# Rescheduling of the next group's front steps (norm, transposes, QK and V projections) inside the FFN back phase

A Trainium2 kernel in raw Bass, reviewed for correctness before it was run.

## The reference

~~~python
import numpy as np
import jax
import jax.numpy as jnp
def _softmax(x, axis=-1):
    return jax.nn.softmax(x, axis=axis)
def _gelu(x):
    return jax.nn.gelu(x, approximate=True)
def _silu(x):
    return jax.nn.silu(x)
def _sigmoid(x):
    return jax.nn.sigmoid(x)
def _layernorm(x, axis=-1, eps=1e-05):
    m = jnp.mean(x, axis=axis, keepdims=True)
    v = jnp.var(x, axis=axis, keepdims=True)
    return (x - m) / jnp.sqrt(v + eps)
def _scatter_add(tgt, idx, src, axis=0):
    return tgt.at[idx].add(src)
def _segment_sum(src, seg, n):
    return jax.ops.segment_sum(src, seg, n)
kernel_name = 'mk_vit_tower_cls_d1_tok_img1024_r4_9d7a92'
def setup_inputs(seed: int=0):
    np.random.seed(seed)
    _w = jnp.asarray
    def _rec_inputs():
        import jax
        import jax.numpy as jnp
        _rk = jax.random.key(seed)
        x = -0.00016672 + 0.999947 * jax.random.normal(jax.random.fold_in(_rk, 1), (64, 96, 96, 3), jnp.float32)
        cls_tok = 0.02 * jax.random.normal(jax.random.fold_in(_rk, 5), (1, 1, 256), jnp.float32)
        return (x, cls_tok)
    x, cls_tok = _rec_inputs()
    def _L0_tok_setup():
        import jax, jax.numpy as jnp
        import numpy as np
        P = 16
        E = 256
        def patchify(images, patch_size):
            B, H, W, C = images.shape
            hp, wp = (H // patch_size, W // patch_size)
            x = images.reshape(B, hp, patch_size, wp, patch_size, C)
            x = x.transpose(0, 1, 3, 2, 4, 5)
            return x.reshape(B, hp * wp, patch_size * patch_size * C)
        key = jax.random.key(seed)
        k_img, k_w, k_b, k_pos = jax.random.split(key, 4)
        B, H, W, C = (64, 96, 96, 3)
        patch_dim = P * P * C
        patch_count = H // P * (W // P)
        images = jax.random.normal(k_img, (B, H, W, C), dtype=jnp.float32)
        W_proj = jax.random.normal(k_w, (E, patch_dim), dtype=jnp.float32) * patch_dim ** (-0.5)
        b_proj = jax.random.normal(k_b, (E,), dtype=jnp.float32) * 0.02
        pos_emb = jax.random.normal(k_pos, (patch_count, E), dtype=jnp.float32) * 0.02
        return {'images': images, 'W_proj': W_proj, 'b_proj': b_proj, 'pos_emb': pos_emb}
    _L0_tok_all = _L0_tok_setup()
    _L0_tok_in = {k: v for k, v in _L0_tok_all.items() if k in ('W_proj', 'b_proj', 'pos_emb')}
    del _L0_tok_all
    def _L0_attn_setup():
        import jax, jax.numpy as jnp
        import numpy as np
        from math import sqrt
        EMBED = 256
        HEADS = 16
        key = jax.random.key(seed)
        k1, k2, k3, k4, k5 = jax.random.split(key, 5)
        x = jax.random.normal(k1, (2, 512, EMBED), dtype=jnp.float32)
        s = 1.0 / sqrt(EMBED)
        W_qkv = jax.random.normal(k2, (EMBED, 3 * EMBED), dtype=jnp.float32) * s
        b_qkv = jax.random.normal(k3, (3 * EMBED,), dtype=jnp.float32) * 0.01
        W_out = jax.random.normal(k4, (EMBED, EMBED), dtype=jnp.float32) * s
        b_out = jax.random.normal(k5, (EMBED,), dtype=jnp.float32) * 0.01
        return {'x': x, 'W_qkv': W_qkv, 'b_qkv': b_qkv, 'W_out': W_out, 'b_out': b_out}
    _L0_attn_all = _L0_attn_setup()
    _L0_attn_in = {k: v for k, v in _L0_attn_all.items() if k in ('W_qkv', 'b_qkv', 'W_out', 'b_out')}
    del _L0_attn_all
    def _L0_ffn_setup():
        import jax, jax.numpy as jnp
        import numpy as np
        B, S, D_MODEL, D_HIDDEN = (4, 512, 256, 1024)
        def act_quant(x):
            scale = 127.0 / jnp.clip(jnp.max(jnp.abs(x), axis=-1, keepdims=True), 1e-05)
            return jnp.clip(jnp.round(x * scale), -128, 127) / scale
        def weight_quant(w):
            scale = 1.0 / jnp.clip(jnp.mean(jnp.abs(w)), 1e-05)
            return jnp.clip(jnp.round(w * scale), -1, 1) / scale
        def bit_linear(x, w):
            xq = x + jax.lax.stop_gradient(act_quant(x) - x)
            wq = w + jax.lax.stop_gradient(weight_quant(w) - w)
            return jnp.einsum('bsd,hd->bsh', xq, wq)
        def depthwise_conv1d(x_bcl, w, b):
            y = jax.lax.conv_general_dilated(x_bcl, w, window_strides=(1,), padding=[(1, 1)], dimension_numbers=('NCH', 'OIH', 'NCH'), feature_group_count=x_bcl.shape[1])
            return y + b[None, :, None]
        key = jax.random.key(seed)
        ks = jax.random.split(key, 5)
        lim1 = 1.0 / np.sqrt(D_MODEL)
        lim2 = 1.0 / np.sqrt(D_HIDDEN)
        limc = 1.0 / np.sqrt(3.0)
        return {'x': jax.random.normal(ks[0], (B, S, D_MODEL), dtype=jnp.float32), 'w1': jax.random.uniform(ks[1], (D_HIDDEN, D_MODEL), jnp.float32, -lim1, lim1), 'conv_w': jax.random.uniform(ks[2], (D_HIDDEN, 1, 3), jnp.float32, -limc, limc), 'conv_b': jax.random.uniform(ks[3], (D_HIDDEN,), jnp.float32, -limc, limc), 'w2': jax.random.uniform(ks[4], (D_MODEL, D_HIDDEN), jnp.float32, -lim2, lim2)}
    _L0_ffn_all = _L0_ffn_setup()
    _L0_ffn_in = {k: v for k, v in _L0_ffn_all.items() if k in ('w1', 'conv_w', 'conv_b', 'w2')}
    del _L0_ffn_all
    return {'x': x, 'cls_tok': cls_tok, 'L0_tok_W_proj': _L0_tok_in['W_proj'], 'L0_tok_b_proj': _L0_tok_in['b_proj'], 'L0_tok_pos_emb': _L0_tok_in['pos_emb'], 'L0_attn_W_qkv': _L0_attn_in['W_qkv'], 'L0_attn_b_qkv': _L0_attn_in['b_qkv'], 'L0_attn_W_out': _L0_attn_in['W_out'], 'L0_attn_b_out': _L0_attn_in['b_out'], 'L0_ffn_w1': _L0_ffn_in['w1'], 'L0_ffn_conv_w': _L0_ffn_in['conv_w'], 'L0_ffn_conv_b': _L0_ffn_in['conv_b'], 'L0_ffn_w2': _L0_ffn_in['w2']}
def reference(x, cls_tok, L0_tok_W_proj, L0_tok_b_proj, L0_tok_pos_emb, L0_attn_W_qkv, L0_attn_b_qkv, L0_attn_W_out, L0_attn_b_out, L0_ffn_w1, L0_ffn_conv_w, L0_ffn_conv_b, L0_ffn_w2):
    import jax
    import jax.numpy as jnp
    def _L0_tok_ref(images, W_proj, b_proj, pos_emb):
        import jax, jax.numpy as jnp
        import numpy as np
        P = 16
        E = 256
        def patchify(images, patch_size):
            B, H, W, C = images.shape
            hp, wp = (H // patch_size, W // patch_size)
            x = images.reshape(B, hp, patch_size, wp, patch_size, C)
            x = x.transpose(0, 1, 3, 2, 4, 5)
            return x.reshape(B, hp * wp, patch_size * patch_size * C)
        patches = patchify(images, P)
        out = jnp.einsum('bnd,ed->bne', patches, W_proj) + b_proj + pos_emb[None, :, :]
        return out
    def _L0_attn_ref(x, W_qkv, b_qkv, W_out, b_out):
        import jax, jax.numpy as jnp
        import numpy as np
        from math import sqrt
        EMBED = 256
        HEADS = 16
        B, N, E = x.shape
        H = HEADS
        d = E // H
        qkv = x @ W_qkv + b_qkv
        q, k, v = jnp.split(qkv, 3, axis=2)
        q = q.reshape(B, N, H, d)
        k = k.reshape(B, N, H, d)
        v = v.reshape(B, N, H, d)
        energy = jnp.einsum('bqhe,bkhe->bqhk', q, k)
        attn = jax.nn.softmax(energy, axis=-1) / sqrt(E)
        out = jnp.einsum('bihv,bvhd->bihd', attn, v)
        out = out.reshape(B, N, E)
        return out @ W_out + b_out
    def _L0_ffn_ref(x, w1, conv_w, conv_b, w2):
        import jax, jax.numpy as jnp
        import numpy as np
        B, S, D_MODEL, D_HIDDEN = (4, 512, 256, 1024)
        def act_quant(x):
            scale = 127.0 / jnp.clip(jnp.max(jnp.abs(x), axis=-1, keepdims=True), 1e-05)
            return jnp.clip(jnp.round(x * scale), -128, 127) / scale
        def weight_quant(w):
            scale = 1.0 / jnp.clip(jnp.mean(jnp.abs(w)), 1e-05)
            return jnp.clip(jnp.round(w * scale), -1, 1) / scale
        def bit_linear(x, w):
            xq = x + jax.lax.stop_gradient(act_quant(x) - x)
            wq = w + jax.lax.stop_gradient(weight_quant(w) - w)
            return jnp.einsum('bsd,hd->bsh', xq, wq)
        def depthwise_conv1d(x_bcl, w, b):
            y = jax.lax.conv_general_dilated(x_bcl, w, window_strides=(1,), padding=[(1, 1)], dimension_numbers=('NCH', 'OIH', 'NCH'), feature_group_count=x_bcl.shape[1])
            return y + b[None, :, None]
        h = bit_linear(x, w1)
        h = depthwise_conv1d(h.transpose(0, 2, 1), conv_w, conv_b)
        h = h.transpose(0, 2, 1)
        h = jax.nn.silu(h)
        return bit_linear(h, w2)
    h = _L0_tok_ref(x, L0_tok_W_proj, L0_tok_b_proj, L0_tok_pos_emb)
    h = jnp.concatenate([jnp.broadcast_to(cls_tok, (h.shape[0], 1, h.shape[2])), h], axis=1)
    h = h + _L0_attn_ref(_layernorm(h, axis=-1), L0_attn_W_qkv, L0_attn_b_qkv, L0_attn_W_out, L0_attn_b_out)
    h = h + _L0_ffn_ref(_layernorm(h, axis=-1), L0_ffn_w1, L0_ffn_conv_w, L0_ffn_conv_b, L0_ffn_w2)
    return h
_drawn_inputs = setup_inputs
def setup_inputs(seed=0):
    import zlib
    import numpy as np
    out = dict(_drawn_inputs(seed))
    spreads = {}
    factors = {'cls_tok': 12.337,
     'L0_tok_b_proj': 2.752,
     'L0_tok_pos_emb': 2.821,
     'L0_attn_b_qkv': 47.333,
     'L0_attn_b_out': 5.674}
    for name, (base, spread) in spreads.items():
        noise = np.random.default_rng([zlib.crc32(name.encode()), seed]).standard_normal(out[name].shape)
        drawn = base * np.exp(spread * noise) if base else spread * noise
        out[name] = jnp.asarray(drawn.astype(out[name].dtype))
    for name, factor in factors.items():
        out[name] = (out[name] * factor).astype(out[name].dtype)
    return out
~~~

## The kernel before

This version passed the check below.

Parts that the change does not touch are left out, as marked.

~~~python
from contextlib import ExitStack
import numpy as np
import concourse.bass as bass
from concourse import mybir
F32 = mybir.dt.float32
BF16 = mybir.dt.bfloat16
ALU = mybir.AluOpType
ACT = mybir.ActivationFunctionType
AX = mybir.AxisListType
IMAGES, SIDE, CHANNELS = 64, 96, 3
PATCH = 16
GRID = SIDE // PATCH
TOKENS = GRID * GRID + 1
E = 256
HEADS = 16
DH = E // HEADS
HIDDEN = 1024
PATCH_DIM = PATCH * PATCH * CHANNELS
STRIP = PATCH * CHANNELS
LN_EPS = 1e-5
QUANT_EPS = 1e-5
QUANT_MAX = 127.0
ATTN_SCALE = E ** -0.5
ROUND = 12582912.0
P = 128
GI = 16
GROUPS = IMAGES // GI
GT = GI * TOKENS
HALF = GT // 2
HI = GI // 2
TILES = -(-GT // P)
ROWS = [min(P, GT - t * P) for t in range(TILES)]
BAND = GI * GRID
PC = PATCH_DIM // P
EC = E // P
HC = HIDDEN // P
PAIRS = GI // 2
SPAN = 64 + TOKENS
HH = HEADS // 2
TRI = 3
TK = TRI * TOKENS
NTRI = -(-HEADS // TRI)
DV = DH + 1
PITCH = TOKENS + 1
BANK = 512
XFILLS = 2 * PC
SIDE_POOL = (0, 2, 4, 6)
ROUND_ACT, ROUND_POOL = (1, 3, 5), (2, 4)
RING, HS_RING = 4, 3
QFILLS = 8
C_ID, C_ONE = 0, P
C_SUM = 2 * P
C_ALL = C_SUM + HEADS
# ... lines 54 to 64 left out
PER_GROUP = dict(
    x_left=8 * GRID, x_right=8 * GRID, xt_filled=XFILLS, xt_evac=XFILLS, patch_filled=TILES, h0_added=TILES,
    stats1=TILES, mv1=TILES, var1=TILES, rstd1=TILES, xn1=TILES, h0b=TILES, xnt_filled=TILES, xnt_evac=TILES,
    qk_filled=QFILLS, qk_evac=QFILLS, kb=16 * HH, v_filled=TILES, v_ready=TILES, v_stored=32, vblk=16 * HEADS,
    s_filled=PAIRS, mx=PAIRS, sub=PAIRS, probs=PAIRS, pt_filled=PAIRS, pt_evac=PAIRS,
    av_filled=PAIRS, rec=PAIRS, o_ready=PAIRS, ot_filled=PAIRS, ot_evac=PAIRS,
    op_filled=TILES, h1=TILES, stats2=TILES, mv2=TILES, var2=TILES, rstd2=TILES, xn2=TILES, am2=TILES,
    clip1=2, inv1=2, sc1=2, q1s=TILES, q1=TILES, q1t_filled=TILES, q1t_evac=TILES, dg1=TILES, rb_filled=TILES,
    rbc=1, g_filled=HC, hs=HC, acc0=HC, acc1=HC, side=len(SIDE_POOL), acc2_pool=len(SIDE_POOL), acc2=HC - len(SIDE_POOL), u=HC, mag=HC, amax=HC, amt_filled=1, am3=2, clip2=1, inv2=1,
    sc2=1, dg2=TILES, sb_filled=TILES, us=HC, q2=HC - len(ROUND_ACT) - len(ROUND_POOL), up_act=len(ROUND_ACT), q2_act=len(ROUND_ACT),
    up_pool=len(ROUND_POOL), q2_pool=len(ROUND_POOL), y_filled=TILES, out_ready=TILES, out_stored=16 * TILES,
)
CREDIT = dict(out_ready=1, out_stored=1)
def build(nc, x, cls_tok, w_proj, b_proj, pos, w_qkv, b_qkv, w_out, b_out, w1, conv_w, conv_b, w2, consts, out):
    ctx = ExitStack()
    with ctx:
        def sb(name, shape, dt=F32):
            return ctx.enter_context(nc.sbuf_tensor(name, shape, dt))
        def sem(name):
            return ctx.enter_context(nc.semaphore(name))
# ... lines 85 to 90 left out
        t1 = sb("t1", [P, EC, HIDDEN], BF16)
        t2 = sb("t2", [P, HC, E], BF16)
        bqk = sb("bqk", [P, 4])
        bv = sb("bv", [P, E])
        bo = sb("bo", [P, E])
        cw = sb("cw", [P, HC, 3])
        cb = sb("cb", [P, HC])
        table = sb("table", [P, TILES, E])
        wstat = sb("wstat", [P, 12])
# ... lines 100 to 110 left out
        vblk = sb("vblk", [TK, GI, HEADS, DV])
        region = sb("region", [P, HC * GT])
        u = region[:, :].rearrange("p (c n) -> p c n", c=HC)
        probs = region[:, 0:3 * GT].rearrange("p (s h k) -> p s h k", s=3, h=HEADS)
        PTW = NTRI * SPAN
        pT = region[:, 3 * GT:3 * GT + 2 * PTW].rearrange("p (s j q) -> p s j q", s=2, j=NTRI)
        o_tok = region[:, 3 * GT + 2 * PTW:3 * GT + 2 * PTW + 2 * E].rearrange("p (s e) -> p s e", s=2)
        assert 3 * GT + 2 * PTW + 2 * E <= HC * GT
        mxb = sb("mxb", [P, 2, HEADS])
        recb = sb("recb", [P, 2, HEADS])
        oT = xlnT
        h1 = sb("h1", [P, TILES, E])
        st2 = sb("st2", [P, TILES, 6])
        mv2 = sb("mv2", [P, TILES, 2])
        small2 = sb("small2", [P, 7, TILES])
        xn2 = sb("xn2", [P, TILES, E])
        xn1 = xn2
        q1 = sb("q1", [P, 2, E], BF16)
        q1T = sb("q1T", [P, EC, GT], BF16)
        diag = sb("diag", [P, TILES, P])
        rbc = sb("rbc", [P, GT])
        hs = sb("hs", [P, HS_RING, GI * PITCH + 2])
        acc = sb("acc", [P, RING, GT])
        amax = sb("amax", [P, GT])
        small3 = sb("small3", [P, 4, TILES])
        q2 = sb("q2", [P, HC, GT], BF16)
        pt37 = xn2[0:TOKENS, 0:2, :]
        q2_flat = q2[:, :, :].rearrange("p c n -> p (c n)")
        wp_raw = q2_flat.bitcast(F32)[:, 0:2 * PATCH_DIM].rearrange("p (m k) -> p m k", m=2)
        w1_raw = region[:, 0:HC * E]
        w2_raw = region[:, HC * E:2 * HC * E]
        tern1 = q2_flat[:, 0:HC * E]
        tern2 = q2_flat[:, HC * E:2 * HC * E]
        ps = ctx.enter_context(nc.psum_tensor("ps", [P, 8 * BANK], F32))
        def bank(b, n=1):
            return ps[:, b * BANK:(b + n) * BANK]
        held = sem("held")
        vscr = nc.dram_tensor("vscr", [GT, E], F32).ap()
        tscr = nc.dram_tensor("tscr", [GT, E], F32).ap()
        S = {name: sem(name) for name in PER_GROUP}
        def upto(name, g, n=None):
            k = PER_GROUP[name]
            return g * k + (k if n is None else n) + CREDIT.get(name, 0)
        ld_cst, ld_wp, ld_w, ld_small, ld_tab, ld_w1, ld_w2 = (sem(n) for n in (
            "ld_cst", "ld_wp", "ld_w", "ld_small", "ld_tab", "ld_w1", "ld_w2"))
        tab_sum, tab_stored, tab_loaded, tab_zero = (sem(n) for n in ("tab_sum", "tab_stored", "tab_loaded", "tab_zero"))
        cleared, kb_cleared, wpt_filled, wpt_ready = (sem(n) for n in (
            "cleared", "kb_cleared", "wpt_filled", "wpt_ready"))
        w_abs, w_tot, w_mean, w_inv, w1_step, w2_step, tern, ternT_filled, ternT_ready = (sem(n) for n in (
            "w_abs", "w_tot", "w_mean", "w_inv", "w1_step", "w2_step", "tern", "ternT_filled", "ternT_ready"))
        identb_ready, vones, bv_scaled = sem("identb_ready"), sem("vones"), sem("bv_scaled")
        x_v = x.rearrange("(g b) (hp i) (wp j) c -> g wp (b hp) i (j c)", b=GI, i=PATCH, j=PATCH)
        out_v = out.rearrange("(g b) n e -> g (b n) e", b=GI)
        def pairs_of(t):
            return -(-(t * P + ROWS[t]) // (2 * TOKENS))
        def mid_order(with_front):
            order = []
            for s in range(PAIRS + 1):
                if s < PAIRS:
                    order.append(("scores", s))
                if s == 0:
                    order += [("qk_late", 6), ("qk_late", 7)]
                order += [("project", t) for t in range(2) if pairs_of(t) + 4 == s]
                if s >= 1:
                    order.append(("turn_probs", s - 1))
                if s < PAIRS:
                    order.append(("exp", s))
                order += [(k, s - d) for k, d in (("values", 2), ("turn_out", 3)) if s - d >= 0]
                if s == 0:
                    order += [("residual", t) for t in range(TILES)]
            order += [("pixels", 0), ("pixels", 1), ("values", 7), ("project", 2), ("norm2", 0), ("turn_out", 6),
                      ("pixels", 2), ("pixels", 3), ("pixels", 4), ("norm2", 1), ("project", 3), ("pixels", 5),
                      ("pixels", 6), ("turn_out", 7), ("norm2", 2), ("pixels", 7), ("pixels", 8), ("pixels", 9),
                      ("norm2", 3), ("project", 4), ("pixels", 10), ("pixels", 11)]
            return order if with_front else [(k, i) for k, i in order if k not in FRONT_STEPS]
        def back_order(with_front):
            first = range(TILES - 1)
            order = [("load_silu", 0), ("patch", 0), ("scale1", 0)] + [("diag1", t) for t in first]
            order += [("row_scale1", t) for t in first]
            order += [("quant1", 0), ("quant1", 1), ("norm2", 4), ("scale1", 1), ("diag1", 4), ("quant1", 2),
                      ("quant1", 3), ("row_scale1", 4), ("quant1", 4), ("rbc", 0), ("embed", 0), ("expand", 0),
                      ("expand", 1), ("patch", 1)]
            front = {0: [("norm1", 0), ("turn1", 0), ("embed", 1), ("patch", 2)],
                     1: [("norm1", 1), ("turn1", 1), ("embed", 2), ("patch", 3)],
                     2: [("norm1", 2), ("turn1", 2), ("embed", 3), ("patch", 4)],
                     3: [("norm1", 3), ("turn1", 3), ("embed", 4), ("qk", 0)],
                     4: [("norm1", 4), ("turn1", 4), ("qk", 1)],
                     5: [("qk", 2), ("qk", 3)],
                     6: [("vals", 0), ("vals", 1)],
                     7: [("keep_vals", 0), ("keep_vals", 1), ("vals", 2), ("vals", 3)],
                     8: [("keep_vals", 2), ("keep_vals", 3), ("vals", 4), ("qk", 4)],
                     9: [("keep_vals", 4), ("qk", 5)]}
            for c in range(HC + 3):
                if 2 <= c + 1 < HC:
                    order.append(("expand", c + 1))
                if c < HC:
                    order.append(("hidden", c))
                if 0 <= c - 1 < HC:
                    order.append(("conv", c - 1))
                order += front.get(c, [])
                order += [(k, c - d) for k, d in (("silu", 2), ("absmax", 3)) if 0 <= c - d < HC]
            order += [("turn_max", 0), ("scale2", 0)]
            order += [("diag2", t) for t in range(TILES)] + [("row_scale2", t) for t in range(TILES)]
            order += [("quant2", c) for c in range(HC)] + [("down", c) for c in range(HC)]
            order += [("result", t) for t in range(TILES)]
            return order if with_front else [(k, i) for k, i in order if k not in FRONT_STEPS]
        FRONT_STEPS = {"pixels", "patch", "embed", "norm1", "turn1", "qk", "vals", "keep_vals"}
        FRONT0 = [("pixels", i) for i in range(XFILLS)] + [
            ("patch", 0), ("patch", 1), ("embed", 0), ("patch", 2), ("embed", 1), ("norm1", 0), ("turn1", 0),
            ("patch", 3), ("embed", 2), ("norm1", 1), ("turn1", 1), ("patch", 4), ("embed", 3), ("norm1", 2),
            ("turn1", 2), ("embed", 4), ("norm1", 3), ("turn1", 3), ("qk", 0), ("norm1", 4), ("turn1", 4)]\
            + [("qk", i) for i in range(1, 4)] + [("w_sum", 0), ("w_sum", 1), ("w_scale", 0)]\
            + [(k, t) for t in range(TILES) for k in ("vals", "keep_vals")] + [("qk", 4), ("qk", 5), ("ternary", 0), ("ternary", 1)]\
            + [("turn_weights", 0)]
        def run(engine, steps):
            def play(order, g):
                for name, i in order:
                    if name in steps:
                        steps[name](g + 1 if name in FRONT_STEPS else g, i)
            play(FRONT0, -1)
            with engine.Fori(0, GROUPS - 1) as g:
                play(mid_order(True) + back_order(True), g)
            play(mid_order(False) + back_order(False), GROUPS - 1)
        QK = [(n, m) for m0 in (2, 0) for n in range(2) for m in (m0, m0 + 1)]
        def taps(c, k):
            return hs[:, c % HS_RING, k:k + GI * PITCH].rearrange("p (b n) -> p b n", b=GI)[:, :, 0:TOKENS]
        def wait_conv(engine, g, c):
            if c in SIDE_POOL:
                engine.wait_ge(S["acc2_pool"], upto("acc2_pool", g, SIDE_POOL.index(c) + 1))
            else:
                engine.wait_ge(S["acc2"], upto("acc2", g, sum(k not in SIDE_POOL for k in range(c + 1))))
        def hidden_bank(c):
            return 2 * ((c + 1) % 2)
        def project_at(t):
            return bank([7, 7, 2, 3, 7][t])[:, 0:E]
        def qk_bank(i):
            return bank(5 if i in (1, 3, 7) else 4)
        def down_at(t):
            return bank([6, 7, 5][t // 2])[:, (t % 2) * E:(t % 2 + 1) * E]
        block = ctx.enter_context(nc.Block())
        @block.sync
        def _(sp):
            def load_x(g):
                for wp in range(GRID):
                    sp.dma_start(xr[:, wp, :].rearrange("p (i k) -> p i k", i=PATCH), x_v[g, wp])\
                        .then_inc(S["x_left" if wp < GRID // 2 else "x_right"], 16)
            sp.dma_start(wp_raw, w_proj.rearrange("(m p) k -> p m k", p=P)).then_inc(ld_wp, 16)
            load_x(0)
            sp.wait_ge(tab_sum, 1)
            sp.dma_start(tscr.rearrange("(b n) e -> n b e", n=TOKENS),
                         pt37[:, 0:1, :].to_broadcast([TOKENS, GI, E])).then_inc(tab_stored, 16)
            sp.wait_ge(tab_stored, 16)
            full = (TILES - 1) * P
            sp.dma_start(table[:, 0:TILES - 1, :], tscr[0:full].rearrange("(t p) e -> p t e", p=P))\
                .then_inc(tab_loaded, 16)
            sp.dma_start(table[0:ROWS[-1], TILES - 1, :], tscr[full:GT]).then_inc(tab_loaded, 16)
            sp.dma_start(w1_raw.rearrange("p (c k) -> p c k", c=HC), w1.rearrange("(c p) k -> p c k", p=P))\
                .then_inc(ld_w1, 16)
            sp.dma_start(wqkv[:, :, :], w_qkv.rearrange("(m p) n -> p m n", p=P)).then_inc(ld_w, 16)
            sp.dma_start(wout[:, :, :], w_out.rearrange("(m p) n -> p m n", p=P)).then_inc(ld_w, 16)
            sp.dma_start(w2_raw.rearrange("p (m k) -> p m k", m=EC), w2.rearrange("(m p) k -> p m k", p=P))\
                .then_inc(ld_w2, 16)
            def keys(g, first):
                if not first:
                    sp.wait_ge(S["s_filled"], upto("s_filled", g, 0))
                    sp.sem_inc(held, 1)
                sp.wait_ge(S["qk_evac"], upto("qk_evac", g, 4))
                for h in range(HH):
                    rows = slice(h * DH, (h + 1) * DH)
                    sp.dma_start(kb[rows, :, :, h, :].rearrange("p m b k -> p (m b) k"),
                                 kT[rows, :, :].rearrange("p m (b k) -> p (m b) k", b=GI)).then_inc(S["kb"], 16)
            def values(g, first):
                sp.wait_ge(S["v_ready"], upto("v_ready", g))
                full = (TILES - 1) * P
                sp.dma_start(vscr[0:full].rearrange("(t p) e -> p t e", p=P), v[:, 0:TILES - 1, :])\
                    .then_inc(S["v_stored"], 16)
                sp.dma_start(vscr[full:GT], v[0:ROWS[-1], TILES - 1, :]).then_inc(S["v_stored"], 16)
                if not first:
                    sp.wait_ge(S["av_filled"], upto("av_filled", g, 0))
                    sp.sem_inc(held, 1)
                sp.wait_ge(S["v_stored"], upto("v_stored", g))
                for h in range(HEADS):
                    sp.dma_start(vblk[slot(h) * TOKENS:(slot(h) + 1) * TOKENS, :, h, 0:DH],
                                 vscr[:, h * DH:(h + 1) * DH].rearrange("(b k) d -> k b d", k=TOKENS))\
                        .then_inc(S["vblk"], 16)
            def outputs(g):
                for t in range(TILES):
# ... lines 298 to 313 left out
        def _(pool):
# ... lines 315 to 365 left out
            pool.wait_ge(ld_small, 16 * 6)
            run(pool, dict(conv=conv, quant2=quant2, embed=rstd1, residual=residual, project=rstd2))
        @block.scalar
        def _(act):
# ... lines 370 to 387 left out
            def pixels(g, f):
# ... lines 389 to 392 left out
                act.activation(dst[:, 3 * w:3 * w + 3],
                               bank(4 + f % 2)[:, 0:3 * BAND].rearrange("p (w b h) -> p w b h", w=3, b=GI),
                               ACT.Copy).then_inc(S["xt_evac"], 1)
            def turn1(g, t):
                act.wait_ge(S["xnt_filled"], upto("xnt_filled", g, t + 1))
                r = ROWS[t]
                act.activation(xlnT[:, :, t * P:t * P + r],
                               bank(4 + t % 2)[:, 0:2 * P].rearrange("p (m q) -> p m q", m=2)[:, :, 0:r], ACT.Copy)\
                    .then_inc(S["xnt_evac"], 1)
            def qk(g, i):
                n, m = QK[i]
                act.wait_ge(S["qk_filled"], upto("qk_filled", g, i + 1))
                dst = qT if m < 2 else kT
                act.activation(dst[:, m % 2, n * HALF:(n + 1) * HALF], qk_bank(i)[:, 0:HALF], ACT.Identity,
                               bias=bqk[:, m:m + 1]).then_inc(S["qk_evac"], 1)
# ... lines 408 to 444 left out
            def hidden(g, c):
# ... lines 446 to 448 left out
                act.activation(acc[:, c % RING].rearrange("p (b n) -> p b n", b=GI), taps(c, 1), ACT.Identity,
                               bias=cb[:, c:c + 1], scale=cw[:, c, 1:2]).then_inc(S["acc0"], 1)
            def silu(g, c):
                wait_conv(act, g, c)
                act.activation(u[:, c], acc[:, c % RING], ACT.Silu).then_inc(S["u"], 1)
                act.wait_ge(S["u"], upto("u", g, c + 1))
                act.activation(acc[:, c % RING], u[:, c], ACT.Abs).then_inc(S["mag"], 1)
            def quant2(g, c):
                if c in ROUND_ACT:
                    n = ROUND_ACT.index(c) + 1
                    act.wait_ge(S["us"], upto("us", g, c + 1))
                    act.activation(u[:, c], u[:, c], ACT.Copy, bias=ROUND).then_inc(S["up_act"], 1)
                    act.wait_ge(S["up_act"], upto("up_act", g, n))
                    act.activation(q2[:, c], u[:, c], ACT.Copy, bias=-ROUND).then_inc(S["q2_act"], 1)
            def load_silu(g, _):
                act.activation(wstat[:, 8:9], ident[:, 0:1], ACT.Silu)
            run(act, dict(pixels=pixels, turn1=turn1, qk=qk, qk_late=qk, exp=exp, turn_probs=turn_probs,
                          turn_out=turn_out, load_silu=load_silu, quant1=quant1, rbc=rbc_copy, hidden=hidden,
                          silu=silu, quant2=quant2))
        @block.tensor
        def _(pe):
            def transpose(dst, src):
                n = src.shape[0]
                idt = ident if src.dtype == F32 else identb
                return pe.transpose(dst, src, idt[0:n, 0:n])
            pe.wait_ge(ld_cst, 16)
            pe.wait_ge(ld_wp, 16)
            for k in range(3):
                for a in range(2):
                    for m in range(EC):
                        c = 2 * k + a
                        ins = transpose(bank(k)[:, a * E + m * P:a * E + (m + 1) * P],
                                        wp_raw[:, m, c * P:(c + 1) * P])
                ins.then_inc(wpt_filled, 1)
            def pixels(g, f):
                w, c = divmod(f, PC)
                if c == 0:
                    half = "x_right" if w else "x_left"
                    pe.wait_ge(S[half], upto(half, g))
                if f < 2 and not (isinstance(g, int) and g == 0):
                    pe.wait_ge(S["pt_evac"], upto("pt_evac", g, 0))
                if f >= 2:
                    pe.wait_ge(S["xt_evac"], upto("xt_evac", g, f - 1))
                for k in range(3):
                    ins = transpose(bank(4 + f % 2)[:, k * BAND:(k + 1) * BAND],
                                    xr[:, 3 * w + k, c * P:(c + 1) * P])
                ins.then_inc(S["xt_filled"], 1)
            def patch(g, t):
                if t == 0:
                    pe.wait_ge(wpt_ready, 3)
                    pe.wait_ge(S["xt_evac"], upto("xt_evac", g))
                if t == 1 and not (isinstance(g, int) and g == 0):
                    pe.wait_ge(S["h1"], upto("h1", g, 0))
                if t >= 2:
                    pe.wait_ge(S["h0_added"], upto("h0_added", g, t - 1))
                r = ROWS[t]
                for c in range(PC):
                    ins = pe.matmul(bank(6 + t % 2)[0:r, 0:E], patT[:, c, t * P:t * P + r], wpT[:, c, :],
                                    start=(c == 0), stop=(c == PC - 1))
                ins.then_inc(S["patch_filled"], 1)
            def turn1(g, t):
                r = ROWS[t]
                pe.wait_ge(S["xn1"], upto("xn1", g, t + 1))
                if t >= 2:
                    pe.wait_ge(S["xnt_evac"], upto("xnt_evac", g, t - 1))
                if t == TILES - 1:
                    pe.wait_ge(S["qk_evac"], upto("qk_evac", g, 1))
                for m in range(EC):
                    ins = transpose(bank(4 + t % 2)[:, m * P:m * P + r], xn1[0:r, t, m * P:(m + 1) * P])
                ins.then_inc(S["xnt_filled"], 1)
            def qk(g, i):
                n, m = QK[i]
                if i == 0:
                    if isinstance(g, int) and g == 0:
                        pe.wait_ge(ld_w, 32)
                    pe.wait_ge(S["xnt_evac"], upto("xnt_evac", g, -(-HALF // P)))
                if i == 1:
                    pe.wait_ge(S["xnt_evac"], upto("xnt_evac", g))
                if i >= 2:
                    pe.wait_ge(S["qk_evac"], upto("qk_evac", g, {5: 5, 6: 6}.get(i, i - 1)))
                if i == 7:
                    pe.wait_ge(S["out_ready"], upto("out_ready", g, 0))
                for k in range(EC):
                    ins = pe.matmul(qk_bank(i)[:, 0:HALF], wqkv[:, k, m * P:(m + 1) * P],
                                    xlnT[:, k, n * HALF:(n + 1) * HALF], start=(k == 0), stop=(k == EC - 1))
                ins.then_inc(S["qk_filled"], 1)
            def vals(g, t):
                r = ROWS[t]
                if t == 0:
                    pe.wait_ge(S["h0_added"], upto("h0_added", g))
                if t >= 2:
                    pe.wait_ge(S["v_ready"], upto("v_ready", g, t - 1))
                for k in range(EC):
                    ins = pe.matmul(bank(6 + t % 2)[0:r, 0:E], xlnT[:, k, t * P:t * P + r], wqkv[:, k, 2 * E:3 * E],
                                    start=(k == 0), stop=(k == EC - 1))
                ins.then_inc(S["v_filled"], 1)
            def sbank(p):
                return 2 * ((p + 1) % 2)
            def scores(g, p):
                if p == 0:
                    pe.wait_ge(S["qk_evac"], upto("qk_evac", g, 6))
                    pe.wait_ge(S["kb"], upto("kb", g))
                if p == PAIRS // 2:
                    pe.wait_ge(S["qk_evac"], upto("qk_evac", g))
                if p >= 2:
                    pe.wait_ge(S["sub"], upto("sub", g, p - 1))
                for m in range(EC):
                    for i in range(2):
                        img = 2 * p + i
                        w = 64 if i == 0 else TOKENS
                        ins = pe.matmul(bank(sbank(p) + m)[64 * i:64 * i + w, 0:HALF],
                                        qT[:, m, img * TOKENS:img * TOKENS + w],
                                        kb[:, m, img].rearrange("p h k -> p (h k)"), start=True, stop=True)
                ins.then_inc(S["s_filled"], 1)
            def turn_probs(g, p):
                pe.wait_ge(S["probs"], upto("probs", g, p + 1))
                if p == 0:
                    pe.wait_ge(S["qk_evac"], upto("qk_evac", g))
                    pe.wait_ge(S["out_ready"], upto("out_ready", g, 0))
                if p >= 1:
                    pe.wait_ge(S["pt_evac"], upto("pt_evac", g, p))
                flat = probs[:, p % 3].rearrange("p h k -> p (h k)")
                for j in range(NTRI):
                    a = triple_start(j) * TOKENS
                    ins = transpose(bank(4 + j // 3)[0:TK, (j % 3) * SPAN:(j % 3 + 1) * SPAN], flat[0:SPAN, a:a + TK])
                ins.then_inc(S["pt_filled"], 1)
            def values(g, p):
                pe.wait_ge(S["pt_evac"], upto("pt_evac", g, p + 1))
                if p == 0:
                    pe.wait_ge(vones, 1)
                    pe.wait_ge(S["vblk"], upto("vblk", g))
                    pe.wait_ge(S["v_ready"], upto("v_ready", g))
                if p >= 1:
                    pe.wait_ge(S["o_ready"], upto("o_ready", g, p))
                for j in range(NTRI):
                    h, n = TRI * j, min(TRI, HEADS - TRI * j)
                    for i in range(2):
                        w = 64 if i == 0 else TOKENS
                        ins = pe.matmul(bank(6)[64 * i:64 * i + w, h * DV:(h + n) * DV],
                                        pT[0:TK, p % 2, j, 64 * i:64 * i + w],
                                        vblk[:, 2 * p + i, h:h + n, :].rearrange("p h d -> p (h d)"),
                                        start=True, stop=True)
                ins.then_inc(S["av_filled"], 1)
            def turn_out(g, p):
                pe.wait_ge(S["o_ready"], upto("o_ready", g, p + 1))
                if p >= 1:
                    pe.wait_ge(S["ot_evac"], upto("ot_evac", g, p))
                for t in range(2):
                    if p == pairs_of(t) + 1:
                        pe.wait_ge(S["h1"], upto("h1", g, t + 1))
                for m in range(EC):
                    ins = transpose(bank(7)[:, m * P:m * P + SPAN], o_tok[0:SPAN, p % 2, m * P:(m + 1) * P])
                ins.then_inc(S["ot_filled"], 1)
# ... lines 602 to 626 left out
            def expand(g, c):
# ... lines 628 to 637 left out
                ins.then_inc(S["g_filled"], 1)
            def turn_max(g, _):
                pe.wait_ge(S["amax"], upto("amax", g))
                for t in range(TILES):
                    ins = transpose(bank(0, 2)[0:ROWS[t], t * P:(t + 1) * P], amax[:, t * P:t * P + ROWS[t]])
                ins.then_inc(S["amt_filled"], 1)
            def row_scale2(g, t):
                row_scale(g, t, 2, "dg2", "sb_filled")
            def down(g, c):
                if c in ROUND_ACT:
                    pe.wait_ge(S["q2_act"], upto("q2_act", g, ROUND_ACT.index(c) + 1))
                elif c in ROUND_POOL:
                    pe.wait_ge(S["q2_pool"], upto("q2_pool", g, ROUND_POOL.index(c) + 1))
                else:
                    pe.wait_ge(S["q2"], upto("q2", g, sum(k not in ROUND_ACT + ROUND_POOL for k in range(c + 1))))
                for t in range(TILES):
                    r = ROWS[t]
                    ins = pe.matmul(down_at(t)[0:r], q2[:, c, t * P:t * P + r], t2[:, c, :],
                                    start=(c == 0 and t % 2 == 0), stop=(c == HC - 1), skip_group_check=True)
                    if c == HC - 1:
                        ins.then_inc(S["y_filled"], 1)
            def w_scale(g, _):
                pe.wait_ge(w_abs, 2)
                pe.matmul(bank(3)[:, 0:2], ones, wstat[:, 0:2], start=True, stop=True).then_inc(w_tot, 1)
            def turn_weights(g, _):
                pe.wait_ge(tern, 2)
                pe.wait_ge(identb_ready, 1)
                for m in range(EC):
                    for c in range(HC):
                        ins = transpose(bank(1 + m).bitcast(BF16)[:, c * P:(c + 1) * P],
                                        tern1[:, c * E + m * P:c * E + (m + 1) * P])
                    ins.then_inc(ternT_filled, 1)
                for half in range(2):
                    for c in range(HC // 2):
                        for m in range(EC):
                            ins = transpose(bank([3, 0][half]).bitcast(BF16)[:, (2 * c + m) * P:(2 * c + m + 1) * P],
                                            tern2[:, m * HIDDEN + (half * 4 + c) * P:m * HIDDEN + (half * 4 + c + 1) * P])
                    ins.then_inc(ternT_filled, 1)
                pe.wait_ge(ternT_ready, 4)
            run(pe, dict(pixels=pixels, patch=patch, qk=qk, qk_late=qk, vals=vals, scores=scores,
                         turn_probs=turn_probs, values=values, turn_out=turn_out, project=project, quant1=quant1,
                         turn1=turn1, row_scale1=row_scale1, expand=expand, turn_max=turn_max,
                         row_scale2=row_scale2, down=down, w_scale=w_scale, turn_weights=turn_weights))
        @block.vector
        def _(dve):
# ... lines 683 to 692 left out
            dve.tensor_scalar(bv[:, :], bv[:, :], ATTN_SCALE, None, ALU.mult).then_inc(bv_scaled, 1)
            def embed(g, t):
                r = ROWS[t]
                if isinstance(g, int) and g == 0 and t == 0:
# ... lines 697 to 704 left out
                dve.bn_aggr(mv1[0:r, t, :], st1[0:r, t, :]).then_inc(S["mv1"], 1)
            def norm1(g, t):
                r = ROWS[t]
                dve.wait_ge(S["rstd1"], upto("rstd1", g, t + 1))
                dve.tensor_scalar(xn1[0:r, t, :], h0[0:r, t, :], mv1[0:r, t, 0:1], small1[0:r, 1, t:t + 1],
                                  ALU.subtract, ALU.mult).then_inc(S["xn1"], 1)
            def keep_vals(g, t):
                r = ROWS[t]
                if t == 0 and not (isinstance(g, int) and g == 0):
# ... lines 714 to 764 left out
            def scale1(g, part):
                ts = slice(0, TILES - 1) if part == 0 else slice(TILES - 1, TILES)
                top, clip, sc, back, inv = (small2[:, k, ts] for k in range(2, 7))
                dve.wait_ge(S["am2"], upto("am2", g, ts.stop))
# ... lines 769 to 778 left out
            def diag1(g, t):
                if t in (0, TILES - 1):
                    dve.wait_ge(S["sc1"], upto("sc1", g, 1 + t // (TILES - 1)))
                diagonal(t, small2[:, 5, :], "dg1")
            def diag2(g, t):
                if t == 0:
                    dve.wait_ge(S["sc2"], upto("sc2", g))
# ... lines 786 to 804 left out
            def conv(g, c):
# ... lines 806 to 809 left out
                if c not in SIDE_POOL:
                    dve.wait_ge(S["acc1"], upto("acc1", g, c + 1))
                    dve.scalar_tensor_tensor(out=a, in0=taps(c, 2), scalar=cw[:, c, 2:3], in1=a,
                                             op0=ALU.mult, op1=ALU.add).then_inc(S["acc2"], 1)
            def absmax(g, c):
                dve.wait_ge(S["mag"], upto("mag", g, c + 1))
                if c >= 1:
                    dve.wait_ge(S["amax"], upto("amax", g, c))
                dve.tensor_tensor(amax[:, :], acc[:, c % RING], amax[:, :] if c else acc[:, c % RING], ALU.max)\
                    .then_inc(S["amax"], 1)
            def scale2(g, _):
                last = TILES - 1
                dve.wait_ge(S["amt_filled"], upto("amt_filled", g))
# ... lines 823 to 836 left out
            def quant2(g, c):
                if c == 0:
                    dve.wait_ge(S["sb_filled"], upto("sb_filled", g))
                dve.tensor_tensor(u[:, c], u[:, c], bank(2, 2)[:, 0:GT], ALU.mult).then_inc(S["us"], 1)
                for k in ([c - 1] if c else []) + ([c] if c == HC - 1 else []):
                    if k not in ROUND_ACT + ROUND_POOL:
                        dve.wait_ge(S["us"], upto("us", g, k + 1))
                        dve.tensor_scalar(q2[:, k], u[:, k], ROUND, ROUND, ALU.add, ALU.subtract)\
                            .then_inc(S["q2"], 1)
            def result(g, t):
# ... lines 847 to 849 left out
                dve.scalar_tensor_tensor(out=h1[0:r, t, :], in0=down_at(t)[0:r], scalar=small3[0:r, 3, t:t + 1],
                                         in1=h1[0:r, t, :], op0=ALU.mult, op1=ALU.add).then_inc(S["out_ready"], 1)
            def w_sum(g, k):
                dve.wait_ge((ld_w1, ld_w2)[k], 16)
                dve.tensor_reduce(wstat[:, k:k + 1], (w1_raw, w2_raw)[k], AX.X, ALU.add,
                                  apply_absolute_value=True).then_inc(w_abs, 1)
            def w_scale(g, _):
                dve.wait_ge(w_tot, 1)
                dve.tensor_scalar(wstat[:, 4:6], bank(3)[:, 0:2], 1.0 / (HIDDEN * E), QUANT_EPS,
# ... lines 859 to 871 left out
            def turn_weights(g, _):
# ... lines 873 to 875 left out
                for half in range(2):
                    dve.wait_ge(ternT_filled, 3 + half)
                    dve.tensor_copy(t2[:, 4 * half:4 * half + 4, :].rearrange("p c e -> p (c e)"),
                                    bank([3, 0][half]).bitcast(BF16)).then_inc(ternT_ready, 1)
            run(dve, dict(embed=embed, norm1=norm1, keep_vals=keep_vals, scores=scores, values=values, project=project,
                          norm2=norm2, scale1=scale1, diag1=diag1, quant1=quant1, hidden=hidden, conv=conv,
                          absmax=absmax, scale2=scale2, diag2=diag2, quant2=quant2, result=result,
                          w_sum=w_sum, w_scale=w_scale, ternary=ternary, turn_weights=turn_weights))
_INS = ['x', 'cls_tok', 'L0_tok_W_proj', 'L0_tok_b_proj', 'L0_tok_pos_emb', 'L0_attn_W_qkv', 'L0_attn_b_qkv',
        'L0_attn_W_out', 'L0_attn_b_out', 'L0_ffn_w1', 'L0_ffn_conv_w', 'L0_ffn_conv_b', 'L0_ffn_w2']
def kernel(**inputs):
# ... lines 887 to 891 left out
    for name, a in given:
        arrays[f"in_{name}_dram"] = a
        args.append(nc.dram_tensor(f"in_{name}_dram", a.shape, mybir.dt.from_np(a.dtype), kind="ExternalInput").ap())
    args.append(nc.dram_tensor("out_0_dram", (IMAGES, TOKENS, E), F32, kind="ExternalOutput").ap())
# ... lines 896 to 899 left out
~~~

## The change

The next group's front work is spread more evenly over the eight hidden chunks and the tail of the FFN, so that it fills gaps instead of delaying the silu and absmax chain. The second key projection `qk 1` moves ahead of the last normalised tile, because it reads only the first half of `xlnT`. Its wait is relaxed to four evacuations, and the full wait moves to `qk 2`. The last V copies and the last early Q projection slide behind `scale2` and `diag2`, where VectorE and TensorE would otherwise wait.

~~~diff
--- before.py
+++ after.py
@@ -189,38 +189,38 @@
             order += [("row_scale1", t) for t in first]
             order += [("quant1", 0), ("quant1", 1), ("norm2", 4), ("scale1", 1), ("diag1", 4), ("quant1", 2),
                       ("quant1", 3), ("row_scale1", 4), ("quant1", 4), ("rbc", 0), ("embed", 0), ("expand", 0),
                       ("expand", 1), ("patch", 1)]
-            front = {0: [("norm1", 0), ("turn1", 0), ("embed", 1), ("patch", 2)],
-                     1: [("norm1", 1), ("turn1", 1), ("embed", 2), ("patch", 3)],
-                     2: [("norm1", 2), ("turn1", 2), ("embed", 3), ("patch", 4)],
-                     3: [("norm1", 3), ("turn1", 3), ("embed", 4), ("qk", 0)],
-                     4: [("norm1", 4), ("turn1", 4), ("qk", 1)],
-                     5: [("qk", 2), ("qk", 3)],
-                     6: [("vals", 0), ("vals", 1)],
-                     7: [("keep_vals", 0), ("keep_vals", 1), ("vals", 2), ("vals", 3)],
-                     8: [("keep_vals", 2), ("keep_vals", 3), ("vals", 4), ("qk", 4)],
-                     9: [("keep_vals", 4), ("qk", 5)]}
+            front = {0: [("norm1", 0), ("turn1", 0)],
+                     1: [("embed", 1), ("patch", 2)],
+                     2: [("norm1", 1), ("turn1", 1), ("embed", 2), ("patch", 3)],
+                     3: [("norm1", 2), ("turn1", 2), ("embed", 3), ("patch", 4)],
+                     4: [("norm1", 3), ("turn1", 3), ("embed", 4), ("qk", 0)],
+                     5: [("qk", 1), ("norm1", 4), ("turn1", 4)],
+                     6: [("qk", 2), ("vals", 0)],
+                     7: [("keep_vals", 0), ("qk", 3), ("vals", 1)],
+                     8: [("vals", 2), ("keep_vals", 1)],
+                     9: [("vals", 3), ("keep_vals", 2), ("vals", 4)], 10: [("qk", 4)]}
             for c in range(HC + 3):
                 if 2 <= c + 1 < HC:
                     order.append(("expand", c + 1))
                 if c < HC:
                     order.append(("hidden", c))
                 if 0 <= c - 1 < HC:
                     order.append(("conv", c - 1))
-                order += front.get(c, [])
-                order += [(k, c - d) for k, d in (("silu", 2), ("absmax", 3)) if 0 <= c - d < HC]
-            order += [("turn_max", 0), ("scale2", 0)]
-            order += [("diag2", t) for t in range(TILES)] + [("row_scale2", t) for t in range(TILES)]
+                late = [(k, c - d) for k, d in (("silu", 2), ("absmax", 3)) if 0 <= c - d < HC]
+                order += front.get(c, []) + late if c < HC else late + front.get(c, [])
+            order += [("turn_max", 0), ("scale2", 0), ("qk", 5)]
+            order += [("diag2", t) for t in range(TILES)] + [("keep_vals", t) for t in range(3, TILES)] + [("row_scale2", t) for t in range(TILES)]
             order += [("quant2", c) for c in range(HC)] + [("down", c) for c in range(HC)]
             order += [("result", t) for t in range(TILES)]
             return order if with_front else [(k, i) for k, i in order if k not in FRONT_STEPS]
         FRONT_STEPS = {"pixels", "patch", "embed", "norm1", "turn1", "qk", "vals", "keep_vals"}
         FRONT0 = [("pixels", i) for i in range(XFILLS)] + [
             ("patch", 0), ("patch", 1), ("embed", 0), ("patch", 2), ("embed", 1), ("norm1", 0), ("turn1", 0),
             ("patch", 3), ("embed", 2), ("norm1", 1), ("turn1", 1), ("patch", 4), ("embed", 3), ("norm1", 2),
-            ("turn1", 2), ("embed", 4), ("norm1", 3), ("turn1", 3), ("qk", 0), ("norm1", 4), ("turn1", 4)]\
-            + [("qk", i) for i in range(1, 4)] + [("w_sum", 0), ("w_sum", 1), ("w_scale", 0)]\
+            ("turn1", 2), ("embed", 4), ("norm1", 3), ("turn1", 3), ("qk", 0), ("qk", 1), ("norm1", 4),
+            ("turn1", 4), ("qk", 2), ("qk", 3)] + [("w_sum", 0), ("w_sum", 1), ("w_scale", 0)]\
             + [(k, t) for t in range(TILES) for k in ("vals", "keep_vals")] + [("qk", 4), ("qk", 5), ("ternary", 0), ("ternary", 1)]\
             + [("turn_weights", 0)]
         def run(engine, steps):
             def play(order, g):
@@ -522,8 +522,10 @@
                     if isinstance(g, int) and g == 0:
                         pe.wait_ge(ld_w, 32)
                     pe.wait_ge(S["xnt_evac"], upto("xnt_evac", g, -(-HALF // P)))
                 if i == 1:
+                    pe.wait_ge(S["xnt_evac"], upto("xnt_evac", g, TILES - 1))
+                if i == 2:
                     pe.wait_ge(S["xnt_evac"], upto("xnt_evac", g))
                 if i >= 2:
                     pe.wait_ge(S["qk_evac"], upto("qk_evac", g, {5: 5, 6: 6}.get(i, i - 1)))
                 if i == 7:
~~~

## The check

The check is the build for the chip, then a run in the instruction-level simulator with its race detector on. The run must end, and the outputs must be finite and agree with the reference within bounds. The ways it can end:

A. it passes
B. a data race: two accesses to the same memory (SBUF, PSUM or DRAM) that nothing orders, a PSUM bank conflict among them
C. a semaphore race: a wait that different increments can meet, or an increment or clear that is not ordered with a wait and can change what the wait sees
D. deadlock or hang: instructions wait on each other for ever, whether the build finds the cycle, the simulator stops, or the run times out
E. NaN or inf turns up in an output or on the way
F. wrong values: finite, but they differ from the reference by more than the check allows
G. a read of memory that was never written or still holds another tile's data, or an access out of bounds
H. the build refuses the kernel: no space, an operand or instruction that the hardware rules do not allow, or a check of the builder such as low-precision accumulation
I. the chip stops the program with an error

## The review, before the run

TensorE, VectorE, ScalarE and GpSimd replay one global list. A deadlock can therefore come from a wait on something later in that list, and a race from a reuse that only the old list ordered. Some step bodies and the sync engine's main sequence are left out, so those are judged from the visible code.

**Relaxed wait in `qk`, the place deserving least trust.** `QK` gives i=0 (0,2), 1 (0,3), 2 (1,2), 3 (1,3).
- `qk 1` reads `xlnT` columns 0:296, which are tiles 0 to 2, so three evacuations cover the data.
- It writes bank 5, last used by `turn1 3`. That needs `xnt_evac` 4, and `upto("xnt_evac", g, TILES - 1)` is exactly 4.
- `turn1 4` writes bank 4 after `qk 0`. Its `upto("qk_evac", g, 1)` covers that, and its `xnt_evac` wait of 3 covers `turn1 2`.
- `qk 2` reads columns 296:592 and reuses bank 4 after `turn1 4`. The new wait for all five evacuations covers both.
- `qk 3` (bank 5) waits for `qk_evac` 2, `qk 4` (bank 4) for 3 and `qk 5` (bank 4) for 5. Each covers the bank's last reader.
- ScalarE evacuates in the same order as TensorE fills: `turn1 3`, `qk 0`, `qk 1`, `turn1 4`, `qk 2`. `FRONT0` has the same order, so the counts mean the same there.

**Patch and embed chain.** `patch 2, 3, 4` need `h0_added` 1, 2, 3, and embeds 0, 1, 2 come earlier in the list. `embed 4` (c=4) follows `patch 4` (c=3). `norm1 4` (c=5) follows `embed 4`. No forward wait.

**V path, banks 6 and 7.**
- `vals 0` (c=6) waits for all five `h0_added`. All of `xlnT` is evacuated by then, through `qk 2`.
- `vals 2, 3, 4` need `v_ready` 1, 2, 3. `keep_vals` 0, 1, 2 sit at c=7, at c=8 and before `vals 4` at c=9. Each precedes its waiter.
- `keep_vals 3` and `4` come after `diag2`. Their fills are at c=9 and wait on nothing later.

**`down` into banks 6, 7 and 5.**
- `down 0` waits for `q2`. VectorE issues that after `keep_vals 3` and `4`, with the `us` multiplies between. In-order VectorE completion therefore covers banks 6 and 7. The old version relied on the same order, having no TensorE wait on the fifth `v_ready` before `down`.
- Bank 5 held `qk 3`. TensorE passes `qk 5`, which needs `qk_evac` 5, before `down`, so that read is finished.
- No other matmul enters these banks during `down`, so its `start` flags still hold.

**Tail.** `front[10]` is reached, since c runs to `HC + 2`. `turn_max` needs `absmax 7`, which c=10 places first. `qk 5` uses bank 4, apart from `turn_max` (banks 0–1) and `row_scale2` (read from banks 2–3). `row_scale2` needs `diag2`, which is earlier. In the next mid phase, `qk_late 6` waits for `qk_evac` 6 and `scores 0` for 6 plus `kb`.

**FFN rings.** The order of `expand`, `hidden`, `conv`, `silu` and `absmax` among themselves is unchanged. The conditional expression parses as `(front + late) if c < HC else (late + front)`. `absmax 0` at c=3 still precedes `hidden 4`, which reuses its `acc` slot.

**Shared buffers.** `xn1` is `xn2`: every `quant1` precedes `norm1 0`, and next-group `norm2` follows the transposes through the TensorE chain. `oT` is `xlnT`: `turn_out` evacuation follows `vals` and `qk 7` in TensorE order.

**DMA side.** `keys` waits for `qk_evac` 4 and `values` for all of `v_ready`. Both now arrive later, but before `quant2` and so before `result`. Nothing in the back phase waits on their output.

**Counts.** Each group still runs five `vals`, five `keep_vals`, six early `qk`, five `norm1` and five `turn1`. The last group filters out every moved step, because all their names are in `FRONT_STEPS`. Arithmetic, shapes and dtypes do not change.

The remaining doubt is a hidden buffer alias or a hidden wait that depended on the old positions.

A 91%, B 4%, C 1%, D 2%, E 0.5%, F 0.5%, G 0.5%, H 0.3%, I 0.2%.

Forecast: A

## The result

The version passed the check.

## An earlier try

An earlier version of this change deadlocked:

~~~text
DeadlockException: Deadlock detected!
simulate(): machine quiescent with 26 timeline(s) still parked — deadlock:
  core 0 I-161: parked on SemWait { wait: SyncWait { sync_type: semaphore, id: 119, ant_name: Some("v_ready"), wait_mode: sem_ge_reg, wait_value: None, wait_reg: Some("SP_tmp_158") }, receive_overhead_ns: 0 }
  core 0 I-1780: parked on DeviceAcquire { device: Engine { engine: PE, component: WAIT_STAGE }, role: OTHER, parts: DeviceParts { mask: 65535, mode: 0 } }
  core 0 I-1780: parked on SemWait { wait: SyncWait { sync_type: semaphore, id: 119, ant_name: Some("v_ready"), wait_mode: sem_ge_reg, wait_value: None, wait_reg: Some("PE_tmp_1710") }, receive_overhead_ns: 29 }
  core 0 I-1781: parked on DeviceAcquire { device: Engine { engine: PE, component: WAIT_STAGE }, role: OTHER, parts: DeviceParts { mask: 65535, mode: 0 } }
  core 0 I-1783: parked on DeviceAcquire { device: Engine { engine: PE, component: WAIT_STAGE }, role: OTHER, parts: DeviceParts { mask: 65535, mode: 0 } }
[cut]
~~~

From that version to this one:

~~~diff
--- before.py
+++ after.py
@@ -193,30 +193,30 @@
             front = {0: [("norm1", 0), ("turn1", 0)],
                      1: [("embed", 1), ("patch", 2)],
                      2: [("norm1", 1), ("turn1", 1), ("embed", 2), ("patch", 3)],
                      3: [("norm1", 2), ("turn1", 2), ("embed", 3), ("patch", 4)],
                      4: [("norm1", 3), ("turn1", 3), ("embed", 4), ("qk", 0)],
                      5: [("qk", 1), ("norm1", 4), ("turn1", 4)],
                      6: [("qk", 2), ("vals", 0)],
                      7: [("keep_vals", 0), ("qk", 3), ("vals", 1)],
                      8: [("vals", 2), ("keep_vals", 1)],
-                     9: [("vals", 3), ("vals", 4)], 10: [("qk", 4)]}
+                     9: [("vals", 3), ("keep_vals", 2), ("vals", 4)], 10: [("qk", 4)]}
             for c in range(HC + 3):
                 if 2 <= c + 1 < HC:
                     order.append(("expand", c + 1))
                 if c < HC:
                     order.append(("hidden", c))
                 if 0 <= c - 1 < HC:
                     order.append(("conv", c - 1))
                 late = [(k, c - d) for k, d in (("silu", 2), ("absmax", 3)) if 0 <= c - d < HC]
                 order += front.get(c, []) + late if c < HC else late + front.get(c, [])
             order += [("turn_max", 0), ("scale2", 0), ("qk", 5)]
-            order += [("diag2", t) for t in range(TILES)] + [("keep_vals", t) for t in range(2, TILES)] + [("row_scale2", t) for t in range(TILES)]
+            order += [("diag2", t) for t in range(TILES)] + [("keep_vals", t) for t in range(3, TILES)] + [("row_scale2", t) for t in range(TILES)]
             order += [("quant2", c) for c in range(HC)] + [("down", c) for c in range(HC)]
             order += [("result", t) for t in range(TILES)]
             return order if with_front else [(k, i) for k, i in order if k not in FRONT_STEPS]
         FRONT_STEPS = {"pixels", "patch", "embed", "norm1", "turn1", "qk", "vals", "keep_vals"}
         FRONT0 = [("pixels", i) for i in range(XFILLS)] + [
             ("patch", 0), ("patch", 1), ("embed", 0), ("patch", 2), ("embed", 1), ("norm1", 0), ("turn1", 0),
             ("patch", 3), ("embed", 2), ("norm1", 1), ("turn1", 1), ("patch", 4), ("embed", 3), ("norm1", 2),
             ("turn1", 2), ("embed", 4), ("norm1", 3), ("turn1", 3), ("qk", 0), ("qk", 1), ("norm1", 4),
             ("turn1", 4), ("qk", 2), ("qk", 3)] + [("w_sum", 0), ("w_sum", 1), ("w_scale", 0)]\
~~~

## Which parts matter

Each of these was run through the same check:

- the change without its part at lines 193 to 202 (from `front = {0: [("norm1", 0), ("turn1", 0), ("embed", 1), ("patch", 2)],`) of the kernel before: failed with a data race ("RaceCondition: Single-core race (core 0) / WRITE(qT) without proper synchronization with prior op WRITE(qT) which is Activation instruction #128, but this WRITE is only synchronized with Activation instructions through #126. / Prior Instruction I-853 : ACT Activation wait:S[qk_filled]>=R[Activation_tmp_850] out=[dt.float32@qT_set+592:[[1184, 128], [1, 296]]] in=[dt.float32@ps_set+2048:[[4096, 128], [1, 296]], dt.float32@bqk_set+1:[[4, 128], [1, 1]], 1, 0] func=ActivationFunctionType.Identity  update:S[qk_evac]++1")
- the change without its part at lines 210 to 213 (from `order += front.get(c, [])`) of the kernel before: deadlocked ("DeadlockException: Deadlock detected! / simulate(): machine quiescent with 8 timeline(s) still parked — deadlock: /   core 0 I-161: parked on SemWait { wait: SyncWait { sync_type: semaphore, id: 119, ant_name: Some("v_ready"), wait_mode: sem_ge_reg, wait_value: None, wait_reg: Some("SP_tmp_158") }, receive_overhead_ns: 0 }")
- the change without its part at lines 526 to 526 (from `pe.wait_ge(S["xnt_evac"], upto("xnt_evac", g))`) of the kernel before: deadlocked ("DeadlockException: Deadlock detected! / simulate(): machine quiescent with 21 timeline(s) still parked — deadlock: /   core 0 I-1144: parked on DeviceAcquire { device: Engine { engine: PE, component: WAIT_STAGE }, role: OTHER, parts: DeviceParts { mask: 65535, mode: 0 } }")

## Why

TensorE, VectorE, ScalarE and GpSimd replay one global list, and each keeps its own steps; the sync engine has its own sequence. A wait can only be met if its producer does not depend on a step that the waiter holds back. The new order keeps this in the places below.

**`vals 4` and `keep_vals 2`.** TensorE's `vals` waits `upto("v_ready", g, t - 1)` for t >= 2, so `vals 4` needs three V copies. The list has `("keep_vals", 2), ("vals", 4)` at c=9, then `turn_max`, then `scale2`.

The earlier try had `vals 4` at c=9, `turn_max` and `scale2` after the loop, and `keep_vals 2` only after `diag2`. TensorE stood at `vals 4` short of the third `v_ready`. VectorE could not pass `scale2`, which waits on `amt_filled`. TensorE signals that in `turn_max`, behind `vals 4`. The log shows a TensorE instruction and I-161 (an `SP_tmp` register) parked on `v_ready`. VectorE's half is read from the code, since the log is cut. Moving one copy ahead of `vals 4` is the only difference to the passing version.

`keep_vals 3` and `4` may stay behind `scale2`. No `vals` needs more than three, and their fills come at c=9, before `turn_max`.

**`qk 1` ahead of `turn1 4`.** With HALF = 296, `qk 1` reads tiles 0 to 2. It writes bank 5, which `turn1 3` used last, so four evacuations are needed and `TILES - 1` is four. With the old full wait, TensorE waits at `qk 1` for a fifth evacuation whose transpose, `turn1 4`, stands later on TensorE itself. The run without the new wait deadlocked, as this predicts. A wait of three would cover the data but not bank 5 (not run).

**`qk 2`.** It reads columns 296 to 591 and reuses bank 4 after `turn1 4`. The full wait under `if i == 2:` covers both. Its `qk_evac` wait of 1 is met by `qk 0` alone and would not (not run).

**`down` over the V banks.** `keep_vals 3` reads bank 7 and `keep_vals 4` bank 6; `down` writes both. No printed TensorE wait in the back phase covers the next group's fifth `v_ready` before `down`. What orders them is `down 0` waiting on `q2`, which VectorE raises after both copies. The detector accepted this.

**Step counts.** The dictionary and the tail lines must move together.
- Old dictionary with the new tail: `qk 5` is listed twice, at c=9 and after `scale2`, and `keep_vals 3` and `4` twice too. The reported race is between two writes of `qT`; the prior one is a write at `qT_set+592` from bank 4 (`ps_set+2048`) with bias column 1. That is `QK[5]` = (0, 1).
- New dictionary with the old tail: `qk 5`, `keep_vals 3` and `keep_vals 4` drop out of the loop. A trip then gives three `v_ready` where `values` on the sync engine expects five. The log shows I-161 parked on `v_ready`.

These two runs break by doubled and missing steps. They show that the halves belong together, not that the old placement of any step was unsafe.

**Not settled.** The `FRONT0` edit was not run on its own. By reading, the old `FRONT0` would also satisfy the new waits (not run). Nothing isolates the swap to `late + front.get(c, [])`, and nothing shown measures whether the new schedule is faster.

## On a chip

The pass says nothing measured about speed on a chip. By the Trainium skill's "PSUM — Partial Sum Buffer" page, the hardware does not arbitrate two engines on one bank and quadrant, so the `keep_vals` reads of banks 6 and 7 before `down` rest there on VectorE's strict FIFO and on the `q2` increment firing at completion. Nothing shown ran this on a chip.

## The review in hindsight

The forecast was right. Two steps decided it.

One was the V path: "`keep_vals` 0, 1, 2 sit at c=7, at c=8 and before `vals 4` at c=9. Each precedes its waiter." The earlier try failed exactly there, with `keep_vals 2` moved behind `scale2`.

The other was the bank count for `qk 1`: three evacuations for the data, four for bank 5, and the full wait put at `qk 2`. The run that kept the old wait deadlocked.

The line under "Counts" (five `vals`, five `keep_vals`, six early `qk`) covers what broke the two hybrid runs.

The review did not spell out why `keep_vals 3` and `4` may stand behind `scale2` while `keep_vals 2` may not: `scale2` needs `turn_max`, and `vals 4` stands before that on TensorE. Its statement is correct, but that is the boundary which separates the try from the pass.

## What to carry to other kernels

When steps are moved in an order that several engines replay, find where each waiter and its producer stand in it. Then look at what the producer's engine must pass first: a producer moved behind a step that needs something the waiter's own engine issues after the waiter closes a cycle. When a step moves ahead of one on its own engine, recompute its wait from the data it reads and from the last user of the bank it writes. Count every step per trip after the edit, since one left in both lists or in neither showed up here as a race or a deadlock.
